# Pacing the indirect scatter of token rows into the slot buffer on the GpSimd queue

A Trainium2 kernel in raw Bass, reviewed for correctness before it was run.

## The reference

~~~python
import numpy as np
import jax
import jax.numpy as jnp
def _softmax(x, axis=-1):
    return jax.nn.softmax(x, axis=axis)
def _gelu(x):
    return jax.nn.gelu(x, approximate=True)
def _silu(x):
    return jax.nn.silu(x)
def _sigmoid(x):
    return jax.nn.sigmoid(x)
def _layernorm(x, axis=-1, eps=1e-05):
    m = jnp.mean(x, axis=axis, keepdims=True)
    v = jnp.var(x, axis=axis, keepdims=True)
    return (x - m) / jnp.sqrt(v + eps)
def _scatter_add(tgt, idx, src, axis=0):
    return tgt.at[idx].add(src)
def _segment_sum(src, seg, n):
    return jax.ops.segment_sum(src, seg, n)
kernel_name = 'mk_perceiver_d1_seqx_r4_7192e1'
def setup_inputs(seed: int=0):
    np.random.seed(seed)
    _w = jnp.asarray
    def _rec_inputs():
        import jax
        import jax.numpy as jnp
        _rk = jax.random.key(seed)
        x = -0.000125 + 0.9999 * jax.random.normal(jax.random.fold_in(_rk, 1), (8, 64, 256), jnp.float32)
        _lenS = 64 - jax.random.randint(jax.random.fold_in(_rk, 7), (8,), 0, max(1, 64 // 4) + 1, jnp.int32)
        _lenS2 = 1601 - jax.random.randint(jax.random.fold_in(_rk, 8), (8,), 0, max(1, 1601 // 4) + 1, jnp.int32)
        _ctx_1024P = jax.random.normal(jax.random.fold_in(_rk, 11), (8, 16, 256), jnp.float32)
        _ctx_1024c = jax.random.dirichlet(jax.random.fold_in(_rk, 511), 0.3 * jnp.ones((16,), jnp.float32), (8, 1601))
        _ctx_1024t = jnp.einsum('bsk,bkd->bsd', _ctx_1024c, _ctx_1024P)
        _ctx_1024t = _ctx_1024t * jax.lax.rsqrt(jnp.mean(jnp.square(_ctx_1024t)) + 1e-12) * 0.953939
        ctx_1024 = -1.52775e-05 + 0.999936 * (_ctx_1024t + 0.3 * jax.random.normal(jax.random.fold_in(_rk, 611), (8, 1601, 256), jnp.float32))
        return (x, ctx_1024)
    x, ctx_1024 = _rec_inputs()
    def _L0_xattn_setup():
        import jax, jax.numpy as jnp
        import numpy as np
        D_MODEL = 256
        key = jax.random.key(seed)
        ks = jax.random.split(key, 11)
        B, Sq, Skv, D = (16, 512, 512, D_MODEL)
        s = 1.0 / np.sqrt(D)
        return {'q': jax.random.normal(ks[0], (B, Sq, D), jnp.float32), 'k': jax.random.normal(ks[1], (B, Skv, D), jnp.float32), 'v': jax.random.normal(ks[2], (B, Skv, D), jnp.float32), 'Wq': jax.random.normal(ks[3], (D, D), jnp.float32) * s, 'bq': jnp.zeros((D,), jnp.float32), 'Wk': jax.random.normal(ks[4], (D, D), jnp.float32) * s, 'bk': jnp.zeros((D,), jnp.float32), 'Wv': jax.random.normal(ks[5], (D, D), jnp.float32) * s, 'bv': jnp.zeros((D,), jnp.float32), 'Wo': jax.random.normal(ks[6], (D, D), jnp.float32) * s, 'bo': jnp.zeros((D,), jnp.float32)}
    _L0_xattn_all = _L0_xattn_setup()
    _L0_xattn_in = {k: v for k, v in _L0_xattn_all.items() if k in ('Wq', 'bq', 'Wk', 'bk', 'Wv', 'bv', 'Wo', 'bo')}
    del _L0_xattn_all
    def _L0_attn_setup():
        import jax, jax.numpy as jnp
        import numpy as np
        import math
        B, S, D_IN, D_KQ, D_OUT = (4, 512, 256, 256, 256)
        key = jax.random.key(seed)
        ks = jax.random.split(key, 7)
        sc = 0.02
        return {'x': jax.random.normal(ks[0], (B, S, D_IN), jnp.float32), 'Wq': jax.random.normal(ks[1], (D_KQ, D_IN), jnp.float32) * sc, 'bq': jax.random.normal(ks[2], (D_KQ,), jnp.float32) * sc, 'Wk': jax.random.normal(ks[3], (D_KQ, D_IN), jnp.float32) * sc, 'bk': jax.random.normal(ks[4], (D_KQ,), jnp.float32) * sc, 'Wv': jax.random.normal(ks[5], (D_OUT, D_IN), jnp.float32) * sc, 'bv': jax.random.normal(ks[6], (D_OUT,), jnp.float32) * sc}
    _L0_attn_all = _L0_attn_setup()
    _L0_attn_in = {k: v for k, v in _L0_attn_all.items() if k in ('Wq', 'bq', 'Wk', 'bk', 'Wv', 'bv')}
    del _L0_attn_all
    def _L0_ffn_setup():
        import jax, jax.numpy as jnp
        import numpy as np
        D = 256
        F = 4 * D
        E = 8
        NS = 2
        TOP_K = 2
        B, S = (2, 256)
        key = jax.random.key(seed)
        ks = jax.random.split(key, 7)
        w = 1.0 / np.sqrt(D)
        wf = 1.0 / np.sqrt(F)
        return {'x': jax.random.normal(ks[0], (B, S, D), jnp.float32), 'centroids': jax.random.normal(ks[1], (E, D), jnp.float32) * w, 'routing_bias': jnp.zeros((E,), jnp.float32), 'Wfc_r': jax.random.normal(ks[2], (E, F, D), jnp.float32) * w, 'Wproj_r': jax.random.normal(ks[3], (E, D, F), jnp.float32) * wf, 'Wfc_sh': jax.random.normal(ks[4], (NS, F, D), jnp.float32) * w, 'Wproj_sh': jax.random.normal(ks[5], (NS, D, F), jnp.float32) * wf}
    _L0_ffn_all = _L0_ffn_setup()
    _L0_ffn_in = {k: v for k, v in _L0_ffn_all.items() if k in ('centroids', 'routing_bias', 'Wfc_r', 'Wproj_r', 'Wfc_sh', 'Wproj_sh')}
    del _L0_ffn_all
    return {'x': x, 'ctx_1024': ctx_1024, 'L0_xattn_Wq': _L0_xattn_in['Wq'], 'L0_xattn_bq': _L0_xattn_in['bq'], 'L0_xattn_Wk': _L0_xattn_in['Wk'], 'L0_xattn_bk': _L0_xattn_in['bk'], 'L0_xattn_Wv': _L0_xattn_in['Wv'], 'L0_xattn_bv': _L0_xattn_in['bv'], 'L0_xattn_Wo': _L0_xattn_in['Wo'], 'L0_xattn_bo': _L0_xattn_in['bo'], 'L0_attn_Wq': _L0_attn_in['Wq'], 'L0_attn_bq': _L0_attn_in['bq'], 'L0_attn_Wk': _L0_attn_in['Wk'], 'L0_attn_bk': _L0_attn_in['bk'], 'L0_attn_Wv': _L0_attn_in['Wv'], 'L0_attn_bv': _L0_attn_in['bv'], 'L0_ffn_centroids': _L0_ffn_in['centroids'], 'L0_ffn_routing_bias': _L0_ffn_in['routing_bias'], 'L0_ffn_Wfc_r': _L0_ffn_in['Wfc_r'], 'L0_ffn_Wproj_r': _L0_ffn_in['Wproj_r'], 'L0_ffn_Wfc_sh': _L0_ffn_in['Wfc_sh'], 'L0_ffn_Wproj_sh': _L0_ffn_in['Wproj_sh']}
def reference(x, ctx_1024, L0_xattn_Wq, L0_xattn_bq, L0_xattn_Wk, L0_xattn_bk, L0_xattn_Wv, L0_xattn_bv, L0_xattn_Wo, L0_xattn_bo, L0_attn_Wq, L0_attn_bq, L0_attn_Wk, L0_attn_bk, L0_attn_Wv, L0_attn_bv, L0_ffn_centroids, L0_ffn_routing_bias, L0_ffn_Wfc_r, L0_ffn_Wproj_r, L0_ffn_Wfc_sh, L0_ffn_Wproj_sh):
    import jax
    import jax.numpy as jnp
    def _L0_xattn_ref(q, k, v, Wq, bq, Wk, bk, Wv, bv, Wo, bo):
        import jax, jax.numpy as jnp
        import numpy as np
        D_MODEL = 256
        D = q.shape[-1]
        query = q @ Wq + bq
        key_p = k @ Wk + bk
        value = v @ Wv + bv
        scores = jnp.einsum('bqd,bkd->bqk', query / jnp.sqrt(jnp.float32(D)), key_p)
        attn = jax.nn.softmax(scores, axis=-1)
        out = jnp.einsum('bqk,bkd->bqd', attn, value)
        return out @ Wo + bo
    def _L0_attn_ref(x, Wq, bq, Wk, bk, Wv, bv):
        import jax, jax.numpy as jnp
        import numpy as np
        import math
        B, S, D_IN, D_KQ, D_OUT = (4, 512, 256, 256, 256)
        Q = jnp.einsum('bsd,kd->bsk', x, Wq) + bq
        K = jnp.einsum('bsd,kd->bsk', x, Wk) + bk
        V = jnp.einsum('bsd,od->bso', x, Wv) + bv
        scale = 1.0 / math.sqrt(D_KQ)
        attn = jnp.einsum('bqk,bsk->bqs', Q, K) * scale
        s = attn.shape[-1]
        causal = jnp.tril(jnp.ones((s, s), dtype=bool))
        attn = jnp.where(causal[None, :, :], attn, -jnp.inf)
        attn = jax.nn.softmax(attn, axis=-1)
        Z = jnp.einsum('bqs,bso->bqo', attn, V)
        return Z
    def _L0_ffn_ref(x, centroids, routing_bias, Wfc_r, Wproj_r, Wfc_sh, Wproj_sh):
        import jax, jax.numpy as jnp
        import numpy as np
        D = 256
        F = 4 * D
        E = 8
        NS = 2
        TOP_K = 2
        B, S = (2, 256)
        raw = jnp.einsum('bsd,ed->bse', x, centroids)
        routing_scores = jax.nn.sigmoid(raw)
        balanced = jax.nn.sigmoid(raw + routing_bias)
        _, top_idx = jax.lax.top_k(balanced, TOP_K)
        gathered = jnp.take_along_axis(routing_scores, top_idx, axis=-1)
        top_w = jax.nn.softmax(gathered, axis=-1)
        combine = jnp.sum(jax.nn.one_hot(top_idx, E, dtype=x.dtype) * top_w[..., None], axis=-2)
        h_sh = jax.nn.gelu(jnp.einsum('bsd,nfd->bsnf', x, Wfc_sh), approximate=False)
        shared_out = jnp.einsum('bsnf,ndf->bsd', h_sh, Wproj_sh)
        h_r = jax.nn.gelu(jnp.einsum('bsd,efd->bsef', x, Wfc_r), approximate=False)
        expert_out = jnp.einsum('bsef,edf->bsed', h_r, Wproj_r)
        routed_out = jnp.einsum('bsed,bse->bsd', expert_out, combine)
        return x + shared_out + routed_out
    x = x + _L0_xattn_ref(_layernorm(x, axis=-1), ctx_1024, ctx_1024, L0_xattn_Wq, L0_xattn_bq, L0_xattn_Wk, L0_xattn_bk, L0_xattn_Wv, L0_xattn_bv, L0_xattn_Wo, L0_xattn_bo)
    x = x + _L0_attn_ref(_layernorm(x, axis=-1), L0_attn_Wq, L0_attn_bq, L0_attn_Wk, L0_attn_bk, L0_attn_Wv, L0_attn_bv)
    x = x + _L0_ffn_ref(_layernorm(x, axis=-1), L0_ffn_centroids, L0_ffn_routing_bias, L0_ffn_Wfc_r, L0_ffn_Wproj_r, L0_ffn_Wfc_sh, L0_ffn_Wproj_sh)
    return x
_drawn_inputs = setup_inputs
def setup_inputs(seed=0):
    import zlib
    import numpy as np
    out = dict(_drawn_inputs(seed))
    spreads = {'L0_xattn_bq': (0.0, 0.1),
     'L0_xattn_bk': (0.0, 2.0),
     'L0_xattn_bv': (0.0, 0.1),
     'L0_xattn_bo': (0.0, 0.1),
     'L0_ffn_routing_bias': (0.0, 0.1)}
    factors = {'L0_attn_Wq': 4.588, 'L0_attn_bq': 21.651, 'L0_attn_Wk': 4.051, 'L0_attn_bk': 64.0}
    for name, (base, spread) in spreads.items():
        noise = np.random.default_rng([zlib.crc32(name.encode()), seed]).standard_normal(out[name].shape)
        drawn = base * np.exp(spread * noise) if base else spread * noise
        out[name] = jnp.asarray(drawn.astype(out[name].dtype))
    for name, factor in factors.items():
        out[name] = (out[name] * factor).astype(out[name].dtype)
    return out
~~~

## The kernel before

This version passed the check below.

Parts that the change does not touch are left out, as marked.

~~~python
from contextlib import ExitStack
import concourse.bass as bass
from concourse import mybir
ALU = mybir.AluOpType
ACT = mybir.ActivationFunctionType
AX_X = mybir.AxisListType.X
F32 = mybir.dt.float32
F32R = mybir.dt.float32r
U32 = mybir.dt.uint32
P = 128
D = 256
C = D // P
B, SQ, KV = 8, 64, 1601
T = B // 2
N = B * SQ
F = 1024
J = F // P
SHARED, ROUTED, TOP = 2, 8, 2
KT = -(-KV // P)
KREM = KV - (KT - 1) * P
BANK = 512
SCH = -(-KV // BANK)
TG = -(-KT // 4)
STEP_W = C * P + D
EPS = 1e-5
SCALE = 1.0 / 16.0
MASKED = -3.0e38
OVER = (TOP * N - ROUTED) // P
SLOTS = ROUTED + OVER
DIRECT = 2
RING = 4
LEAD = 3
HALF = N // 2
UNITS = 2 * SHARED * J
TAIL = 2
XWQT, XWKT, XWVT, XWO, AWQ, AWK, AWVT = range(7)
XBQ, XBK, XBV, ABQ, ABK, CENT = range(6)
NCOLS = CENT + ROUTED
WARM = 10
# ... lines 40 to 81 left out
def build(nc, x_d, ctx_d, ctx_rest_d, ctxT_start_d, ctxT_rest_d, squares_d, cols_d, rows_d, experts_d, out_d, slot_x_d, results_d):
    with ExitStack() as whole:
        def sb(name, shape, dt=F32, stack=whole):
            return stack.enter_context(nc.sbuf_tensor(name, shape, dt))
        def sem(name):
            return whole.enter_context(nc.semaphore(name))
# ... lines 88 to 205 left out
        psum = whole.enter_context(nc.psum_tensor("psum", [P, 8 * BANK], F32))
        def bank(b, lo=0, n=BANK):
            return psum[:, b * BANK + lo:b * BANK + lo + n]
        PT = 4
        PO = 6
        CHAIN = 7
        def chain_bank(t):
            return CHAIN if t < T - 1 else PT + 1
        V_BANKS = (PT, PT, 3, PT + 1)
        LATE_BANKS = (PO, 3, CHAIN, PT + 1)
        x_start_in, x_rest_in, squares_in, cols_in, rows_in = (
            sem("x_start_in"), sem("x_rest_in"), sem("squares_in"), sem("cols_in"), sem("rows_in"))
        query_squares_in = sem("query_squares_in")
        aq_hi, aq_lo, x1_hi, x1_lo = sem("aq_hi"), sem("aq_lo"), sem("x1_hi"), sem("x1_lo")
        vec_ps, vecs_ready = sem("vec_ps"), sem("vecs_ready")
        ctx_in, ctx_rest_in = [sem("ctx0_in"), sem("ctx1_in")], [sem("ctx0_rest_in"), sem("ctx1_rest_in")]
        ctxT_in = [[sem("ctxT0_start_in"), sem("ctxT0_rest_in")], [sem("ctxT1_start_in"), sem("ctxT1_rest_in")]]
        raw_in = [sem("raw0_in"), sem("raw1_in")]
        ring_in = [sem(f"ring{b}_in") for b in range(RING)]
        xrow_in = [sem(f"xrow{b}_in") for b in range(RING)]
        consts = sem("consts")
        pool_own, dve_own = sem("pool_own"), sem("dve_own")
        bcast_ready, warm_ready = sem("bcast_ready"), sem("warm_ready")
        fold_ps, fold_act, fold_dve = sem("fold_ps"), sem("fold_act"), sem("fold_dve")
        var_ready, rstd_ready = sem("var_ready"), sem("rstd_ready")
        xn1_ready, xT_ps, xT_sb, q_ps, q_sb = (
            sem("xn1_ready"), sem("xT_ps"), sem("xT_sb"), sem("q_ps"), sem("q_sb"))
        scores_ps, nb_ready, exp_done = sem("scores_ps"), sem("nb_ready"), sem("exp_done")
        probT_ps, probT_act, probT_dve = sem("probT_ps"), sem("probT_act"), sem("probT_dve")
        pv_ps, mix_ready, mixT_ps, mixT_sb = sem("pv_ps"), sem("mix_ready"), sem("mixT_ps"), sem("mixT_sb")
        proj_ps, x1_ready, xn2_ready, xn2T_ps, xn2T_sb = (
            sem("proj_ps"), sem("x1_ready"), sem("xn2_ready"), sem("xn2T_ps"), sem("xn2T_sb"))
        tq_ps, tq_sb, c2_sb = sem("tq_ps"), sem("tq_sb"), sem("c2_sb")
        sc2_ps, sm_ready, nb2_ready, prob2_ready = (
            sem("sc2_ps"), sem("sm_ready"), sem("nb2_ready"), sem("prob2_ready"))
        v_ps, v_sb, prob2T_ps, prob2T_sb = sem("v_ps"), sem("v_sb"), sem("prob2T_ps"), sem("prob2T_sb")
        z_ps, x2_ready, xn3_ready, xn3T_ps, xn3T_sb = (
            sem("z_ps"), sem("x2_ready"), sem("xn3_ready"), sem("xn3T_ps"), sem("xn3T_sb"))
        xh_ready, xl_ready = sem("xh_ready"), sem("xl_ready")
        route_ps, rz_ready, sig_ready, gap_ready, tanh_done = (
            sem("route_ps"), sem("rz_ready"), sem("sig_ready"), sem("gap_ready"), sem("tanh_done"))
        chosen_ready, rank_ps, expert_ready, rows_of_ready = (
            sem("chosen_ready"), sem("rank_ps"), sem("expert_ready"), sem("rows_of_ready"))
        slots_zeroed, scattered, second_ready, notes_ready, noted = (
            sem("slots_zeroed"), sem("scattered"), sem("second_ready"), sem("notes_ready"), sem("noted"))
        whi_ready, wlo_ready = sem("whi_ready"), sem("wlo_ready")
        hidden_ps, gelu_done, hhi_ready, hlo_ready = (
            sem("hidden_ps"), sem("gelu_done"), sem("hhi_ready"), sem("hlo_ready"))
        down_ps = sem("down_ps")
        results_zeroed, places_ready, combined_ps = sem("results_zeroed"), sem("places_ready"), sem("combined_ps")
        last_hi_ready, last_lo_ready = sem("last_hi_ready"), sem("last_lo_ready")
        xrowT_ps, xrowT_sb, slot_hidden_ps, slot_gelu = (
            sem("xrowT_ps"), sem("xrowT_sb"), sem("slot_hidden_ps"), sem("slot_gelu"))
        slot_down_ps, y_rows_ready, y_rows_out = (
            sem("slot_down_ps"), sem("y_rows_ready"), sem("y_rows_out"))
        slot_hhi_ready, slot_hlo_ready, dhi_ready, dlo_ready = (
            sem("slot_hhi_ready"), sem("slot_hlo_ready"), sem("dhi_ready"), sem("dlo_ready"))
        picked_in = [sem(f"picked{k}_in") for k in range(TOP)]
        y_ready, y_out = sem("y_ready"), sem("y_out")
        x3_ready = sem("x3_ready")
        H_BANKS, TAIL_BANKS = (0, 1, 4), (7, 5)
        SHARED_BANK = 2
        SLOT_OUT_BANKS, SLOT_X_BANK = (4, 6), 5
        ROUTE_BANK, RANK_BANK = 6, 7
        ORDER = plan()
        NORMS = {item: 3 + n for n, item in enumerate(item for item in ORDER if item[0] in ("proj", "z"))}
        def unit_at(n):
            return n // (2 * J), n % J, (n // J) % 2
        def hidden_bank(n):
            return H_BANKS[n % LEAD] if n < UNITS - TAIL else TAIL_BANKS[n - (UNITS - TAIL)]
        block = whole.enter_context(nc.Block())
        @block.sync
        def _(sp):
            sp.dma_start(squares[:, 0:2], squares_d[:, 0:2]).then_inc(query_squares_in, 16)
            sp.dma_start(cols[:, :, :], cols_d.rearrange("(c p) n -> p c n", p=P)).then_inc(cols_in, 16)
            def load_ctxT(t):
                if t >= 2:
                    sp.wait_ge(scores_ps, SCH * (t - 1))
                for half, part in enumerate((ctxT_start_d, ctxT_rest_d)):
                    sp.dma_start(ctxT[t % 2][half][:, :, :, :], part[t]).then_inc(ctxT_in[t % 2][half], 16)
            def load_ctx(t):
                if t >= 2:
                    sp.wait_ge(pv_ps, t - 1)
                sp.dma_start(ctx[t % 2][:, :, 0:KT - 1, :], ctx_d[t]).then_inc(ctx_in[t % 2], 16)
                sp.dma_start(ctx[t % 2][0:KREM, :, KT - 1, :], ctx_rest_d[t]).then_inc(ctx_rest_in[t % 2], 16)
            load_ctxT(0)
            sp.dma_start(squares[:, 2:7], squares_d[:, 2:7]).then_inc(squares_in, 16)
            load_ctx(0)
            load_ctxT(1)
            sp.dma_start(rows[:, :], rows_d.partition_broadcast(P)).then_inc(rows_in, 16)
            for t in range(1, T - 1):
                load_ctxT(t + 1)
                load_ctx(t)
            load_ctx(T - 1)
            sp.dma_start(raw[0][:, :, :], experts_d[0]).then_inc(raw_in[0], 16)
            sp.wait_ge(pv_ps, T - 1)
            sp.wait_ge(scores_ps, SCH * (T - 1))
            sp.dma_start(raw[1][:, :, :], experts_d[1]).then_inc(raw_in[1], 16)
            sp.wait_ge(consts, 7)
            sp.dma_start(slot_x_d.rearrange("(s p) d -> p s d", p=P),
                         empty_row[:, :].unsqueeze(1).to_broadcast([P, SLOTS, D + 2])).then_inc(slots_zeroed, 16)
            sp.dma_start(results_d[0:TOP * N].rearrange("(s p) d -> p s d", p=P),
                         empty_row[:, 0:D].unsqueeze(1).to_broadcast([P, TOP * T, D])).then_inc(results_zeroed, 16)
            def load(b, expert):
                sp.dma_start(ring[b][:, :, :], experts_d[bass.ds(expert + SHARED, 1)].rearrange("e p j w -> p (e j) w")
                             ).then_inc(ring_in[b], 16)
            sp.wait_ge(pv_ps, T)
            load(2, 2)
            load(3, 3)
            sp.wait_ge(wlo_ready, J)
            load(0, 0)
            slots_x = slot_x_d.rearrange("(s p) d -> p s d", p=P)
            def load_rows(b, slot):
                sp.dma_start(xrow[:, b, :], slots_x[:, bass.ds(slot, 1), :].rearrange("p s d -> p (s d)")
                             ).then_inc(xrow_in[b], 16)
            sp.wait_ge(scattered, 16 * TOP * T)
            load_rows(0, 0)
            sp.wait_ge(wlo_ready, 2 * J)
            load(1, 1)
            for b in range(1, RING):
                load_rows(b, b)
            sp.wait_ge(expert_ready, 1)
            def feed(b, slot):
                expert = sp.value_load(expert_of[0:1, bass.ds(slot, 1)], min_val=0, max_val=ROUTED - 1)
                sp.wait_ge(noted, slot - RING + 1)
                load_rows(b, slot)
                sp.wait_ge(slot_hidden_ps, 2 * (slot - RING) + 2)
                sp.wait_ge(dlo_ready, 2 * (slot - RING) + 2)
                load(b, expert)
            with sp.Fori(1, SLOTS // RING) as turn:
                for b in range(RING):
                    feed(b, turn * RING + b)
            for b in range(SLOTS % RING):
                feed(b, SLOTS - SLOTS % RING + b)
            sp.wait_ge(y_rows_out, 16 * (SLOTS - DIRECT))
            results = results_d[0:TOP * N].rearrange("(k t p) d -> p k t d", k=TOP, p=P)
            for k in range(TOP):
                sp.dma_start(picked[:, k, :, :], results[:, k, :, :]).then_inc(picked_in[k], 16)
            for half in range(2):
                sp.wait_ge(y_ready, half + 1)
                sp.dma_start(out_d[half * HALF:(half + 1) * HALF, :].rearrange("(t p) d -> p t d", p=P),
                             xs[:, 2 * half:2 * half + 2, :]).then_inc(y_out, 16)
            sp.wait_ge(y_out, 16 * 2)
        @block.gpsimd
        def _(pool):
            own = [0]
            def link(ins):
                own[0] += 1
                ins.then_inc(pool_own, 1)
                pool.wait_ge(pool_own, own[0])
            pool.memset(neghalf[:, :], -0.5).then_inc(consts, 1)
            link(pool.memset(ident[:, :], 0.0))
            pool.affine_select(out=ident[:, :], in_=ident[:, :], compare_op=ALU.not_equal, fill=1.0, base=0,
                               pattern=[[-1, P]], channel_multiplier=1).then_inc(consts, 1)
            pool.memset(ones[:, :], 1.0).then_inc(consts, 1)
            link(pool.memset(mask[:, :], 0.0))
            link(pool.affine_select(out=mask[:, :], in_=mask[:, :], compare_op=ALU.is_ge, fill=MASKED, base=0,
                                    pattern=[[-1, P]], channel_multiplier=1))
            pool.memset(mask[SQ:P, 0:SQ], MASKED).then_inc(consts, 1)
            pool.wait_ge(consts, 4)
            pool.tensor_copy(ones_r[:, :], ones[:, :])
            pool.affine_select(out=tri[:, :], in_=ones[:, :], compare_op=ALU.is_ge, fill=0.0, base=-1,
                               pattern=[[1, P]], channel_multiplier=-1).then_inc(consts, 1)
            link(pool.memset(empty_row[:, :], 0.0))
            pool.iota(empty_row[:, D:D + 1], pattern=[[0, 1]], base=TOP * N, channel_multiplier=1,
                      allow_small_or_imprecise_dtypes=True).then_inc(consts, 1)
            pool.wait_ge(consts, 6)
            pool.wait_ge(var_ready, 1)
            pool.tensor_tensor(rstd[:, 0:1], veps[:, 0:1], neghalf[:, 0:1], ALU.pow).then_inc(rstd_ready, 1)
            link(pool.iota(iota128[:, :], pattern=[[P, ROUTED]], base=0, channel_multiplier=0,
                           allow_small_or_imprecise_dtypes=True))
            link(pool.iota(over_no[:, :, :], pattern=[[1, OVER], [0, ROUTED]], base=0, channel_multiplier=0,
                           allow_small_or_imprecise_dtypes=True))
            link(pool.iota(expert_f[:, :], pattern=[[1, SLOTS]], base=0, channel_multiplier=0,
                           allow_small_or_imprecise_dtypes=True))
            link(pool.iota(xn[:, :, D], pattern=[[P, T]], base=0, channel_multiplier=1,
                           allow_small_or_imprecise_dtypes=True))
            link(pool.tensor_copy(before[:, 0, :], empty_row[:, 0:ROUTED]))
            link(pool.memset(ones8[:, :], 1.0))
            pool.iota(iota8[:, :, :], pattern=[[0, T], [1, ROUTED]], base=0, channel_multiplier=0,
                      allow_small_or_imprecise_dtypes=True).then_inc(consts, 1)
            pool.wait_ge(consts, 7)
            pool.wait_ge(var_ready, 2)
            pool.tensor_tensor(rstd[:, 1:T], veps[:, 1:T], neghalf[:, 1:T], ALU.pow).then_inc(rstd_ready, 1)
            for what, *args in ORDER:
                if what in ("proj", "z"):
                    t, = args
                    pool.wait_ge(var_ready, NORMS[what, t])
                    pool.tensor_tensor(rstd[:, t:t + 1], veps[:, t:t + 1], neghalf[:, t:t + 1], ALU.pow
                                       ).then_inc(rstd_ready, 1)
            pool.wait_ge(probT_ps, TG * T)
            link(pool.iota(token_no[:, :], pattern=[[1, N]], base=0, channel_multiplier=0,
                           allow_small_or_imprecise_dtypes=True))
            pool.iota(second[:, :, D], pattern=[[P, T]], base=N, channel_multiplier=1,
                      allow_small_or_imprecise_dtypes=True).then_inc(second_ready, 1)
            for t in range(T):
                pool.wait_ge(xn3_ready, t + 1)
                pool.tensor_copy(second[:, t, 0:D], xn[:, t, 0:D]).then_inc(second_ready, 1)
            pool.wait_ge(slots_zeroed, 16)
            pool.wait_ge(rows_of_ready, 1)
            pool.wait_ge(notes_ready, 1)
            pool.wait_ge(second_ready, T + 1)
            for k, rows_k in enumerate((xn, second)):
                for t in range(T):
                    pool.indirect_dma_start(out=slot_x_d,
                                            out_offset=bass.IndirectOffsetOnAxis(ap=rows_of[:, k, t:t + 1], axis=0),
                                            in_=rows_k[:, t, :], in_offset=None).then_inc(scattered, 16)
            for t in range(T):
                pool.tensor_tensor(xs[:, t, :], xs[:, t, :], xn[:, t, 0:D], ALU.add).then_inc(x3_ready, 1)
            def place_last(n):
                slot = SLOTS - DIRECT + n
                pool.wait_ge(noted, slot + 1)
                number = slot_notes[:, slot, 0:1]
                link(pool.tensor_scalar(token_of[:, 0, n:n + 1], number, N - 0.5, float(N), ALU.is_gt, ALU.mult))
                link(pool.tensor_tensor(token_of[:, 1, n:n + 1], number, token_of[:, 0, n:n + 1], ALU.subtract))
                pool.tensor_scalar(places[:, n, :], token_no[:, :], token_of[:, 1, n:n + 1], None, ALU.is_equal
                                   ).then_inc(places_ready, 1)
            pool.wait_ge(results_zeroed, 16)
            for slot in range(SLOTS - DIRECT):
                if slot == SLOTS - DIRECT - 1:
                    place_last(0)
                pool.wait_ge(noted, slot + 1)
                link(pool.tensor_copy(result_row[:, slot:slot + 1], slot_notes[:, slot, 0:1]))
                pool.wait_ge(y_rows_ready, slot + 3)
                if slot >= 1:
                    pool.wait_ge(y_rows_out, 16 * slot)
                pool.indirect_dma_start(out=results_d,
                                        out_offset=bass.IndirectOffsetOnAxis(ap=result_row[:, slot:slot + 1], axis=0),
                                        in_=y_rows[:, slot, :], in_offset=None).then_inc(y_rows_out, 16)
            place_last(1)
        @block.tensor
        def _(pe):
            def mm(out, lhsT, rhs, first, last):
                return pe.matmul(out, lhsT, rhs, start=first, stop=last)
            def fold_vec(b, at, left, col):
                for m in range(C):
                    for k in range(C):
                        ins = mm(bank(b, at + m, 1), squares[:, left, k, m * P:(m + 1) * P],
                                 cols[:, k, col:col + 1], k == 0, k == C - 1)
                return ins
            def fold_row(b, spread, right):
                for k in range(C):
                    ins = mm(bank(b, 0, D + 1), bcast[:, spread, k, :], squares[:, right, k, :], k == 0, k == C - 1)
                return ins
            pe.wait_ge(warm_ready, 1)
            for _ in range(WARM):
                mm(bank(CHAIN, 0, P), sm[:, :], sm[:, :], True, True)
            pe.wait_ge(query_squares_in, 16)
            for k in range(C):
                for m in range(C):
                    ins = pe.matmul(bank(0, m * D, D), squares[:, XWQT, k, m * P:(m + 1) * P], squares[:, XWKT, k, 0:D],
                                    start=k == 0 and m == 0, stop=k == C - 1, skip_group_check=True)
            ins.then_inc(fold_ps, 1)
            def transpose_x(t, b, at):
                pe.wait_ge(xn1_ready, t + 1)
                for c in range(C):
                    ins = pe.transpose(bank(b, at + c * P, P), xn[:, t, c * P:(c + 1) * P], ident[:, :])
                return ins
            def query(t, b, at):
                for m in range(C):
                    for k in range(C):
                        ins = mm(bank(b, at + m * P, P), aq[:, k, m * P:(m + 1) * P],
                                 xT[:, k, t * P:(t + 1) * P], k == 0, k == C - 1)
                return ins
            pe.wait_ge(consts, 2)
            transpose_x(0, PT, 0).then_inc(xT_ps, 1)
            pe.wait_ge(cols_in, 16)
            fold_vec(2, 0, XWKT, XBQ).then_inc(vec_ps, 1)
            pe.wait_ge(bcast_ready, 1)
            fold_row(1, 0, XWQT).then_inc(fold_ps, 1)
            pe.wait_ge(fold_act, 1)
            pe.wait_ge(xT_sb, 1)
            query(0, PO, 0).then_inc(q_ps, 1)
            transpose_x(1, PT + 1, 0)
            transpose_x(2, PT + 1, D).then_inc(xT_ps, 1)
            transpose_x(3, CHAIN, 0).then_inc(xT_ps, 1)
            def other_queries():
                pe.wait_ge(q_sb, 1)
                pe.wait_ge(aq_lo, 1)
                pe.wait_ge(x1_lo, 2)
                parts = [(k, ap, xp) for ap, xp in ((0, xh), (1, xh), (0, xl)) for k in range(C)]
                for m in range(C):
                    for n, (k, ap, xp) in enumerate(parts):
                        ins = mm(bank((PT, PO)[m], 0, N - P), aq_parts[:, ap, k, m * P:(m + 1) * P], xp[:, k, P:N],
                                 n == 0, n == len(parts) - 1)
                    ins.then_inc(q_ps, 1)
            def scores(t, ch):
                if ch == 0:
                    pe.wait_ge(q_sb, 1 if t == 0 else 3)
                if t == 0 and ch == 1:
                    pe.wait_ge(fold_dve, 1)
                if ch % 2 == 0:
                    pe.wait_ge(ctxT_in[t % 2][ch // 2], 16 * (t // 2 + 1))
                if t >= 1:
                    pe.wait_ge(exp_done, SCH * (t - 1) + ch + 1)
                s = scols(ch)
                at = slice(s.start - ch // 2 * 2 * BANK, s.stop - ch // 2 * 2 * BANK)
                for c in range(C):
                    for b in range(2):
                        ins = mm(psum[b * SQ:(b + 1) * SQ, s], qT[:, c, t * P + b * SQ:t * P + (b + 1) * SQ],
                                 ctxT[t % 2][ch // 2][:, b, c, at], c == 0, c == C - 1)
                ins.then_inc(scores_ps, 1)
            def transpose_probs(t, g):
                if g == 0:
                    pe.wait_ge(exp_done, SCH * (t + 1))
                if g == 0 and t >= 1:
                    pe.wait_ge(probT_act, 3 * t - 1)
                    if t >= 2:
                        pe.wait_ge(v_sb, t - 1)
                elif g == 1 and t >= 1:
                    pe.wait_ge(probT_act, 3 * t)
                elif g == 2:
                    pe.wait_ge(probT_act, 3 * t + 1)
                elif g == 3:
                    pe.wait_ge(probT_dve, t + 1)
                for k in range(4 * g, min(4 * g + 4, KT)):
                    r = P if k < KT - 1 else KREM
                    ins = pe.transpose(bank(PT + g % 2, (k % 4) * P, P)[0:r, :],
                                       prob[:, k * P:k * P + r], ident[:, :])
                ins.then_inc(probT_ps, 1)
            def weigh(t, k0, k1):
                if k0 == 0:
                    pe.wait_ge(ctx_in[t % 2], 16 * (t // 2 + 1))
                    if t == 0:
                        pe.wait_ge(fold_dve, 2)
                    pe.wait_ge(probT_act, 3 * (t + 1))
                    pe.wait_ge(probT_dve, t + 1)
                    if t >= 1:
                        pe.wait_ge(mix_ready, t)
                    if t == 2:
                        pe.wait_ge(xn3T_sb, 1)
                for k in range(k0, k1):
                    r = P if k < KT - 1 else KREM
                    if k == KT - 1:
                        pe.wait_ge(ctx_rest_in[t % 2], 16 * (t // 2 + 1))
                    for b in range(2):
                        ins = mm(bank(PO, 0, D)[b * SQ:(b + 1) * SQ, :], probT[0:r, k, b * SQ:(b + 1) * SQ],
                                 ctx[t % 2][0:r, b, k, :], k == 0, k == KT - 1)
                if k1 == KT:
                    ins.then_inc(pv_ps, 1)
            def chain_mixT(t):
                pe.wait_ge(mix_ready, t + 1)
                if t == 0:
                    pe.wait_ge(fold_dve, 4)
                if 1 <= t < T - 1:
                    pe.wait_ge(sm_ready, t)
                for c in range(C):
                    ins = pe.transpose(bank(chain_bank(t), c * P, P), mix[:, c * P:(c + 1) * P], ident[:, :])
                ins.then_inc(mixT_ps, 1)
            def chain_proj(t):
                pe.wait_ge(mixT_sb, t + 1)
                if t == 0:
                    pe.wait_ge(fold_act, 2)
                for c in range(C):
                    ins = mm(bank(chain_bank(t), 0, D), mixT[:, c, :], wvo[:, c, :], c == 0, c == C - 1)
                ins.then_inc(proj_ps, 1)
            def chain_xn2T(t):
                pe.wait_ge(xn2_ready, t + 1)
                for c in range(C):
                    ins = pe.transpose(bank(chain_bank(t), c * P, P), xn[:, t, c * P:(c + 1) * P], ident[:, :])
                ins.then_inc(xn2T_ps, 1)
            def chain_tq(t):
                pe.wait_ge(xn2T_sb, t + 1)
                if t == 0:
                    pe.wait_ge(fold_act, 3)
                for m in range(C):
                    for k in range(C):
                        ins = mm(bank(chain_bank(t), m * P, P), a2[:, k, m * P:(m + 1) * P], xn2T[:, k, :],
                           k == 0, k == C - 1)
                ins.then_inc(tq_ps, 1)
            def chain_scores(t):
                pe.wait_ge(tq_sb, C * (t + 1))
                for c in range(C):
                    ins = mm(bank(chain_bank(t), 0, P), tq[:, c, :], xn2T[:, c, :], c == 0, c == C - 1)
                ins.then_inc(sc2_ps, 1)
            def chain_v(t):
                if t == T - 1:
                    pe.wait_ge(sm_ready, t + 1)
                if t == T - 2:
                    pe.wait_ge(xn3T_sb, t)
                for c in range(C):
                    ins = mm(bank(V_BANKS[t], 0, D), xn2T[:, c, :], squares[:, AWVT, c, 0:D], c == 0, c == C - 1)
                ins.then_inc(v_ps, 1)
            def chain_prob2T(t):
                pe.wait_ge(prob2_ready, t + 1)
                pe.wait_ge(v_sb, t + 1)
                if t == 0:
                    pe.wait_ge(mix_ready, 2)
                pe.transpose(bank(LATE_BANKS[t], 0, P), prob2[:, :], ident[:, :]).then_inc(prob2T_ps, 1)
            def chain_z(t):
                pe.wait_ge(prob2T_sb, t + 1)
                mm(bank(LATE_BANKS[t], 0, D), prob2T[:, :], v2[:, :], True, True).then_inc(z_ps, 1)
            def chain_xn3T(t):
                pe.wait_ge(xn3_ready, t + 1)
                for c in range(C):
                    ins = pe.transpose(bank(LATE_BANKS[t], c * P, P), xn[:, t, c * P:(c + 1) * P], ident[:, :])
                ins.then_inc(xn3T_ps, 1)
            for ch in range(2):
                scores(0, ch)
            other_queries()
            for ch in range(2, SCH):
                scores(0, ch)
            pe.wait_ge(squares_in, 16)
            pe.wait_ge(q_sb, 3)
            for m in range(C):
# ... lines 611 to 1198 left out
def kernel(**inputs):
# ... lines 1200 to 1233 left out
    args = [nc.dram_tensor(k, v.shape, mb.dt.from_np(v.dtype), kind="ExternalInput").ap() for k, v in arrays.items()]
    out = nc.dram_tensor("out_dram", (N, D), mb.dt.float32, kind="ExternalOutput").ap()
    slot_x = nc.dram_tensor("slot_x_dram", (SLOTS * P, D + 2), mb.dt.float32, kind="Internal").ap()
    results = nc.dram_tensor("results_dram", (TOP * N + SLOTS * P, D), mb.dt.float32, kind="Internal").ap()
# ... lines 1238 to 1241 left out
~~~

## The change

The eight indirect DMAs that scatter normalised token rows from `xn` and `second` into `slot_x_d` used to be issued back to back. The change paces them: from the third onward, GpSimd waits on `scattered` for the scatter issued two places earlier, so at most two are outstanding. The existing completion count is reused, and SP still waits for all eight before it loads slot rows.

~~~diff
--- before.py
+++ after.py
@@ -406,8 +406,10 @@
             pool.wait_ge(notes_ready, 1)
             pool.wait_ge(second_ready, T + 1)
             for k, rows_k in enumerate((xn, second)):
                 for t in range(T):
+                    if k * T + t >= 2:
+                        pool.wait_ge(scattered, 16 * (k * T + t - 1))
                     pool.indirect_dma_start(out=slot_x_d,
                                             out_offset=bass.IndirectOffsetOnAxis(ap=rows_of[:, k, t:t + 1], axis=0),
                                             in_=rows_k[:, t, :], in_offset=None).then_inc(scattered, 16)
             for t in range(T):
~~~

## The check

The check is the build for the chip, then a run in the instruction-level simulator with its race detector on. The run must end, and the outputs must be finite and agree with the reference within bounds. The ways it can end:

A. it passes
B. a data race: two accesses to the same memory (SBUF, PSUM or DRAM) that nothing orders, a PSUM bank conflict among them
C. a semaphore race: a wait that different increments can meet, or an increment or clear that is not ordered with a wait and can change what the wait sees
D. deadlock or hang: instructions wait on each other for ever, whether the build finds the cycle, the simulator stops, or the run times out
E. NaN or inf turns up in an output or on the way
F. wrong values: finite, but they differ from the reference by more than the check allows
G. a read of memory that was never written or still holds another tile's data, or an access out of bounds
H. the build refuses the kernel: no space, an operand or instruction that the hardware rules do not allow, or a check of the builder such as low-precision accumulation
I. the chip stops the program with an error

## The review, before the run

The change adds only waits. It touches no buffer, index, shape or dtype, so the questions are whether the waits can be met and what each one proves.

**Counts.** T = 4 and TOP = 2 give eight DMAs, with i = k*T + t from 0 to 7. Each adds 16 to `scattered`.
- The wait before issue i is `16 * (i - 1)`, which gives 16, 32, 48, 64, 80, 96 for i = 2 to 7.
- At that point i DMAs have been issued, worth 16*i. The threshold is always 16 below what must arrive.
- No wait asks for an increment that has not been issued, so GpSimd cannot block for ever here.
- SP's `sp.wait_ge(scattered, 16 * TOP * T)` asks for 128, which is the whole total. It still holds only when all eight have completed.

**What each new wait proves.** This is the doubtful place.
- At i = 2, DMAs 0 and 1 are both in flight and both increment `scattered`. Nothing waited between them, because the condition is `k * T + t >= 2`.
- The wait for 16 is meant to say that DMA 0 has landed. It can be met by 16 from DMA 0, by 16 from DMA 1, or by a mixture such as 9 + 7.
- The Trainium skill, page "DMA: Bandwidth & Descriptors", says a DMA's sixteen increments come from engines that finish independently. It warns against two in-flight DMAs sharing one semaphore when a wait targets an intermediate count.
- Sharing the GpSimd queue does not order their completions either.
- The same holds on later trips. At i = 3 the wait is 32 with up to 48 possible. Even if DMA 0 is known complete, DMAs 1 and 2 can both supply the remaining 16. Every one of the six waits sits one whole DMA below the outstanding total.

**Comparison with the rest of the kernel.**
- `y_rows_out` also uses intermediate counts, but `pool.wait_ge(y_rows_out, 16 * slot)` drains every earlier DMA before the next is issued. Only one is in flight, so its count is unambiguous.
- `y_out` is waited on only at its total of 32.
- `ring_in`, `xrow_in`, `raw_in` and `picked_in` have one semaphore per buffer.
- `ctxT_in` has one per buffer half, and its reuse is gated by `scores_ps`.
- Before the change `scattered` was waited on, in the code shown, only at its total. The new waits are the first visible ones that break this discipline.

**Data hazards.**
- The scatters write `slot_x_d` after `pool.wait_ge(slots_zeroed, 16)` and after the waits on `rows_of_ready`, `notes_ready` and `second_ready`. These lines are unchanged.
- The version before ran all eight scatters concurrently and passed, so their destinations needed no mutual order.
- SP's read of `slots_x` follows the wait for 128.
- The later `xs` addition only reads `xn`, as the scatter does, so there is no overwrite under an in-flight DMA.
- No consumer relies on the partial waits for data, so an early release would not corrupt a value.

**Deadlock through other engines.** GpSimd may reach `x3_ready` and the result loop later. The scatters it waits for are already issued and depend on nothing after them, so no cycle is added.

**Numerics, bounds, build.** No operand changes. The thresholds are Python constants, and there is no new allocation. `SLOTS` is 15, so `slot_x_d` keeps 1920 rows.

**Least trust.** The place is `pool.wait_ge(scattered, 16 * (k * T + t - 1))`. The values should come out right, but a checker that asks whether one definite set of increments satisfies a wait should reject it at i = 2. It would pass only if the detector takes same-queue DMA completions as ordered. The kernel's habit of separate DMA semaphores argues against that.

Chances: A 20%, B 4%, C 71%, D 2%, E 0.5%, F 1%, G 0.5%, H 0.5%, I 0.5%.

Forecast: C

## The result

The version failed with a semaphore race.

~~~text
SemaphoreRace: Pool (I-396) waits for semaphore $188 scattered >= 16, which can be met by Pool (I-390) (incremented it to 16) and also by Pool (I-393) (incremented it to 32): on hardware the wait may pass after either.
~~~

## The repair

A later version passed the same check. Against the failing version:

~~~diff
--- before.py
+++ after.py
@@ -241,19 +241,19 @@
         v_ps, v_sb, prob2T_ps, prob2T_sb = sem("v_ps"), sem("v_sb"), sem("prob2T_ps"), sem("prob2T_sb")
         z_ps, x2_ready, xn3_ready, xn3T_ps, xn3T_sb = (
             sem("z_ps"), sem("x2_ready"), sem("xn3_ready"), sem("xn3T_ps"), sem("xn3T_sb"))
         xh_ready, xl_ready = sem("xh_ready"), sem("xl_ready")
         route_ps, rz_ready, sig_ready, gap_ready, tanh_done = (
             sem("route_ps"), sem("rz_ready"), sem("sig_ready"), sem("gap_ready"), sem("tanh_done"))
         chosen_ready, rank_ps, expert_ready, rows_of_ready = (
             sem("chosen_ready"), sem("rank_ps"), sem("expert_ready"), sem("rows_of_ready"))
         slots_zeroed, scattered, second_ready, notes_ready, noted = (
-            sem("slots_zeroed"), sem("scattered"), sem("second_ready"), sem("notes_ready"), sem("noted"))
+            sem("slots_zeroed"), [sem("scattered_even"), sem("scattered_odd")], sem("second_ready"), sem("notes_ready"), sem("noted"))
         whi_ready, wlo_ready = sem("whi_ready"), sem("wlo_ready")
         hidden_ps, gelu_done, hhi_ready, hlo_ready = (
             sem("hidden_ps"), sem("gelu_done"), sem("hhi_ready"), sem("hlo_ready"))
         down_ps = sem("down_ps")
         results_zeroed, places_ready, combined_ps = sem("results_zeroed"), sem("places_ready"), sem("combined_ps")
         last_hi_ready, last_lo_ready = sem("last_hi_ready"), sem("last_lo_ready")
         xrowT_ps, xrowT_sb, slot_hidden_ps, slot_gelu = (
             sem("xrowT_ps"), sem("xrowT_sb"), sem("slot_hidden_ps"), sem("slot_gelu"))
         slot_down_ps, y_rows_ready, y_rows_out = (
@@ -312,19 +312,20 @@
             sp.wait_ge(pv_ps, T)
             load(2, 2)
             load(3, 3)
             sp.wait_ge(wlo_ready, J)
             load(0, 0)
             slots_x = slot_x_d.rearrange("(s p) d -> p s d", p=P)
             def load_rows(b, slot):
                 sp.dma_start(xrow[:, b, :], slots_x[:, bass.ds(slot, 1), :].rearrange("p s d -> p (s d)")
                              ).then_inc(xrow_in[b], 16)
-            sp.wait_ge(scattered, 16 * TOP * T)
+            for parity in range(2):
+                sp.wait_ge(scattered[parity], 16 * TOP * T // 2)
             load_rows(0, 0)
             sp.wait_ge(wlo_ready, 2 * J)
             load(1, 1)
             for b in range(1, RING):
                 load_rows(b, b)
             sp.wait_ge(expert_ready, 1)
             def feed(b, slot):
                 expert = sp.value_load(expert_of[0:1, bass.ds(slot, 1)], min_val=0, max_val=ROUTED - 1)
                 sp.wait_ge(noted, slot - RING + 1)
@@ -402,22 +403,22 @@
                 pool.wait_ge(xn3_ready, t + 1)
                 pool.tensor_copy(second[:, t, 0:D], xn[:, t, 0:D]).then_inc(second_ready, 1)
             pool.wait_ge(slots_zeroed, 16)
             pool.wait_ge(rows_of_ready, 1)
             pool.wait_ge(notes_ready, 1)
             pool.wait_ge(second_ready, T + 1)
             for k, rows_k in enumerate((xn, second)):
                 for t in range(T):
                     if k * T + t >= 2:
-                        pool.wait_ge(scattered, 16 * (k * T + t - 1))
+                        pool.wait_ge(scattered[t % 2], 16 * ((k * T + t) // 2))
                     pool.indirect_dma_start(out=slot_x_d,
                                             out_offset=bass.IndirectOffsetOnAxis(ap=rows_of[:, k, t:t + 1], axis=0),
-                                            in_=rows_k[:, t, :], in_offset=None).then_inc(scattered, 16)
+                                            in_=rows_k[:, t, :], in_offset=None).then_inc(scattered[t % 2], 16)
             for t in range(T):
                 pool.tensor_tensor(xs[:, t, :], xs[:, t, :], xn[:, t, 0:D], ALU.add).then_inc(x3_ready, 1)
             def place_last(n):
                 slot = SLOTS - DIRECT + n
                 pool.wait_ge(noted, slot + 1)
                 number = slot_notes[:, slot, 0:1]
                 link(pool.tensor_scalar(token_of[:, 0, n:n + 1], number, N - 0.5, float(N), ALU.is_gt, ALU.mult))
                 link(pool.tensor_tensor(token_of[:, 1, n:n + 1], number, token_of[:, 0, n:n + 1], ALU.subtract))
                 pool.tensor_scalar(places[:, n, :], token_no[:, :], token_of[:, 1, n:n + 1], None, ALU.is_equal
~~~

## Why

**The lines.** The fault comes from three things together:
- one semaphore for every scatter: `.then_inc(scattered, 16)`;
- the new wait `pool.wait_ge(scattered, 16 * (k * T + t - 1))`;
- the guard `if k * T + t >= 2:`, which leaves the first two scatters with no wait between them.

**The first ambiguous wait.** Write i for `k * T + t`, which runs from 0 to 7 because T = 4 and k is 0 or 1. Trips 0 and 1 each issue a scatter worth 16. Trip 2 then waits for 16 * (2 - 1) = 16, while 32 are on their way.

The author's meaning was "scatter 0 has landed". The count cannot say that, since 16 can be reached through either scatter.

**The tool's message.** It names a wait for `scattered >= 16`. Only i = 2 has that threshold, so the waiter I-396 belongs to trip 2. I-390 "incremented it to 16" and I-393 "incremented it to 32", so they are the scatters of trips 0 and 1. The checker does not take issue order on the Pool queue as completion order: "on hardware the wait may pass after either."

**The later trips.** The thresholds for i = 3 to 7 are 32, 48, 64, 80 and 96, against issued totals of 48, 64, 80, 96 and 112. Each sits 16 short of the total, so each has the same weakness by arithmetic. The message names only the wait of trip 2; these were not reported.

**A sound wait of similar shape.** `pool.wait_ge(y_rows_out, 16 * slot)` also uses a rising threshold on a DMA semaphore, and that loop was in the version that passed. There the threshold equals everything issued so far, so only full completion can meet it.

**What the repair does.** `scattered` becomes a pair of semaphores, and the scatter increments `scattered[t % 2]`. T is even, so `t % 2` equals i % 2 and the trips alternate. The wait becomes `pool.wait_ge(scattered[t % 2], 16 * ((k * T + t) // 2))`:
- i = 2: even >= 16, issued on even: trip 0, total 16.
- i = 3: odd >= 16, issued on odd: trip 1, total 16.
- i = 4 and 5: 32, issued total 32 on each.
- i = 6 and 7: 48, issued total 48 on each.

Every threshold now equals the whole total issued on its own semaphore. At most one scatter per semaphore is outstanding, so each wait has one meaning. Two scatters may still overlap, one of each parity, so the intended pacing is kept.

SP's wait has to follow the split. Each parity receives four scatters, 64 in all, and the loop waits for `16 * TOP * T // 2` = 64 on both. Together these stand for the old total of 128.

This is a cure and not a silencing, because the wait now proves what it was written to prove. All the changed lines belong to it: the declaration, the increment, the Pool wait and the SP loop.

**What is not settled.** The version before, with no pacing at all, passed, so removing the waits also passes this check. Keeping one semaphore and waiting for 16 * i would be unambiguous too, but would allow only one scatter at a time; not run. Nothing shows whether the pacing changes the run time.

## On a chip

The ambiguity is real on a chip: the Trainium skill, page "DMA: Bandwidth & Descriptors", says the sixteen increments of one DMA come from engines that finish independently, and that two DMAs in flight on one semaphore can fill each other's count. From the code, the harm would be that the limit of two outstanding scatters need not hold. Wrong data is not to be expected, since SP still waits for the full 128 and the version with all eight scatters unpaced passed the check; no chip run is shown.

## The review in hindsight

The forecast was right in letter, line and trip. The deciding step was to set each threshold against the total already issued: "The threshold is always 16 below what must arrive." Those words first served to rule out a hang. The same numbers then showed that at i = 2 the 16 "can be met by 16 from DMA 0, by 16 from DMA 1, or by a mixture".

The comparison with `y_rows_out` was also sound, because it separated a rising threshold that drains everything from one that leaves a DMA outstanding. The review kept apart the question of values, which it closed with SP's wait for 128, from the question of what a wait proves.

Its main doubt, whether the detector might treat completions on one queue as ordered, is answered by the message: it does not. No real flaw stands out.

## What to carry to other kernels

When a change throttles DMAs with a semaphore they already share, write down for each wait the threshold and the total that can have been issued on that semaphore before the wait passes. If the threshold is below that total and DMAs that make it up can be in flight together, do not read the wait as naming a particular DMA, even when all were issued from one queue. One way to keep up to n DMAs in flight is to use n semaphores in rotation so that each wait asks for everything issued on its own, and to split any later wait on the old total to match.
